# A change to a kernel

A Trainium2 kernel in raw Bass for eight cores. Each change is traced through the code before it is run; then its result is given, and at the end why.

## The inputs

From the reference program:

~~~python
kernel_name = 'mk_flamingo_gated_d1_seqx_r2_7ab65c'
~~~

The reference program's inputs, by name, type and shape, before any split over the cores:

~~~text
x: float32 [4, 1024, 512]
ctx_1024: float32 [4, 2048, 512]
mask_BxS2_ik0: int32 [4, 2048]
g_xattn: float32 [1]
g_ffn: float32 [1]
L0_xattn_Wq: float32 [512, 512]
L0_xattn_bq: float32 [512]
L0_xattn_Wk: float32 [512, 512]
L0_xattn_bk: float32 [512]
L0_xattn_Wv: float32 [512, 512]
L0_xattn_bv: float32 [512]
L0_ffn_m1: float32 [512, 64]
L0_ffn_m2: float32 [64, 32, 64]
L0_ffn_mb: float32 [32, 64]
L0_ffn_w1: float32 [512, 32, 64]
L0_ffn_w2: float32 [64, 32, 512]
L0_ffn_b2: float32 [512]
~~~

## The kernel

This version passes the check below. Parts that the changes do not touch are left out, as marked.

~~~python
from collections import namedtuple
from contextlib import ExitStack
from math import prod
import concourse.bass as bass
from concourse import mybir
F32 = mybir.dt.float32
F16 = mybir.dt.float16
I32 = mybir.dt.int32
ACT = mybir.ActivationFunctionType
ALU = mybir.AluOpType
AX_X = mybir.AxisListType.X
P = 128
B, SQ, SKV, D, H = 4, 1024, 2048, 512, 16
CORES = 8
W = D // H
SCALE = float(W) ** -0.5
MASKED = 10000.0
EPS = 1e-5
D1, D2 = 32, 64
DFF = D1 * D2
DL = 64
KT = D // P
FT = DFF // P
N = 512
BANKS = 8
HG = P // W
GROUPS = H // HG
CC = SKV // N
JT = SKV // P
ST = N // P
HALF = KT // 2
LN_STEPS = 10
# ... lines 33 to 60 left out
AT_OUT_H, AT_MASK, AT_ONES = 73728, 86016, 90112
AT_PROBS = {(0, 0): AT_STAGE[1], (0, 1): AT_W["k"], (1, 0): AT_W["v"], (1, 1): AT_PAIR_H}
AT_SUMS = (AT_PAIR_L, AT_OUT_H)
def norm_statistics(dve, n, moments, stats, small, step):
    base = LN_STEPS * n
    var_eps, root, inv, tmp, rstd = (small[:, k, :] for k in range(5))
    total, gap, mean = (moments[:, k, :] for k in range(3))
    dve.wait_ge(step, base + 1)
    dve.tensor_tensor(total, stats[:, :, 1], stats[:, :, 4], ALU.add)
    dve.tensor_tensor(gap, stats[:, :, 1], stats[:, :, 4], ALU.subtract)
    dve.tensor_tensor(tmp, stats[:, :, 2], stats[:, :, 5], ALU.add).then_inc(step, 1)
    dve.wait_ge(step, base + 2)
    dve.tensor_scalar(mean, total, 0.5, None, ALU.mult)
    dve.tensor_tensor(inv, gap, gap, ALU.mult)
    dve.tensor_scalar(rstd, tmp, 1.0 / D, EPS, ALU.mult, ALU.add).then_inc(step, 1)
    dve.wait_ge(step, base + 3)
    dve.scalar_tensor_tensor(var_eps, inv, 0.25, rstd, ALU.mult, ALU.add).then_inc(step, 1)
def norm_scale(dve, n, small, sqrt_done, step, unit=1.0):
    base = LN_STEPS * n
    var_eps, root, inv, tmp, rstd = (small[:, k, :] for k in range(5))
    dve.wait_ge(sqrt_done, n + 1)
    dve.reciprocal(inv, root).then_inc(step, 1)
    dve.wait_ge(step, base + 5)
    dve.tensor_tensor(tmp, inv, inv, ALU.mult).then_inc(step, 1)
    dve.wait_ge(step, base + 6)
    dve.tensor_tensor(rstd, tmp, var_eps, ALU.mult).then_inc(step, 1)
    dve.wait_ge(step, base + 7)
    dve.tensor_scalar(tmp, rstd, -0.5 * unit, 1.5 * unit, ALU.mult, ALU.add).then_inc(step, 1)
    dve.wait_ge(step, base + 8)
    dve.tensor_tensor(rstd, inv, tmp, ALU.mult).then_inc(step, 1)
def norm_root(act, n, small, sqrt_done, step):
    act.wait_ge(step, LN_STEPS * n + 4)
    act.activation(small[:, 1, :], small[:, 0, :], ACT.Sqrt).then_inc(sqrt_done, 1)
def pair_product(pe, out, left, right, tiles=range(KT), start=True, stop=True):
    for k in tiles:
        (lh, ll), (rh, rl) = left(k), right(k)
        pe.matmul(out, lh, rh, start=start and k == tiles[0], stop=False)
        pe.matmul(out, lh, rl, start=False, stop=False)
        last = pe.matmul(out, ll, rh, start=False, stop=stop and k == tiles[-1])
    return last
def project(nc, ctx, arena, ident, banks, x, ctxT, mask, WqT, WkT, WvT, bq, bk, stacks, V, maxima, neg_max, shift, shift_loaded, w1, w2,
            w_spilled, spill_stored, g_attn, g_ffn, gate):
    K, Q = stacks
    RING = 4
    STAGES = 3
# ... lines 106 to 110 left out
    STEPS = [("K", 0, m) for m in range(GROUPS)] + [("T", 0, k) for k in range(KT)]
    STEPS += [("Q", 0, m) for m in range(GROUPS)] + [("V", 0, s) for s in range(ST)]
    for kind, c in (("K", 1), ("V", 1), ("K", 2), ("K", 3), ("V", 2), ("V", 3)):
        STEPS += [(kind, c, at) for at in range(ST)]
    assert GROUPS == ST and CC == 4
    def number(kind, c, at):
        return STEPS.index((kind, c, at))
    SPILL_RING = 4
    SPILL_COLS = DFF // 2
    SPILLS = 2 * KT * DFF // SPILL_COLS
    SPILL_F = SPILL_COLS // D
    OUT_RING = 4
    _first = number("K", 1, 1)
    SPILL_STEPS = [_first + (len(STEPS) - _first) * i // SPILLS for i in range(SPILLS)]
    C3_PIECE = sum(n < number("V", 1, ST - 1) for n in SPILL_STEPS)
    FIRST_SET = number("V", 0, 0)
    assert FIRST_SET + len(SETS) == len(STEPS)
    TURN_STEP = FIRST_SET + TURN_AFTER + 2
    two_step = [n for n, step in enumerate(STEPS) if step[0] != "V"]
    LOS = {n: i for i, n in enumerate(two_step)}
    def sb(name, shape, dt):
        return ctx.enter_context(nc.sbuf_tensor(name, shape, dt))
    def sem(name):
        return ctx.enter_context(nc.semaphore("p_" + name))
    stage = [carve(arena, AT_STAGE[i], (KT, N), F32) for i in range(STAGES)]
    w_pair = {n: carve(arena, AT_W[n], (2, KT, D), F16) for n in "kvq"}
    w_h, w_l = ({n: w_pair[n][:, i] for n in "kvq"} for i in range(2))
    pair_h = carve(arena, AT_PAIR_H, (2, KT, N), F16)
    pair_l = carve(arena, AT_PAIR_L, (2, KT, N), F16)
    out_h = carve(arena, AT_OUT_H, (3, GROUPS, N), F16)
    out_l = V[:, 3 * ST:, :].rearrange("p j d -> p (j d)").bitcast(F16).rearrange("p (i g n) -> p i g n", i=2, g=GROUPS)
    mask_spread = V[:, 2 * ST:3 * ST, :].rearrange("p j d -> p (j d)").bitcast(I32)
    spill_pair = carve(arena, AT_SPILL, (2, KT, D), F16)
    bq_f = sb("bq_f", [P, KT], F32)
    bq_s = sb("bq_s", [P, KT], F32)
    bk_f = sb("bk_f", [P, KT], F32)
    ones_h = carve(arena, AT_ONES, (N,), F16)[0:H * CC]
    mask_b = carve(arena, AT_MASK, (SKV,), F16)
# ... lines 149 to 154 stand in the diff
    ident_zero = sem("ident_zero")
    ident_ready = sem("ident_ready")
    pads_ready = sem("pads_ready")
    ones_ready = sem("ones_ready")
    bias_ready = sem("bias_ready")
    spread_loaded = sem("spread_loaded")
    spread_ready = sem("spread_ready")
    split_hi = sem("split_hi")
    split_lo = {n: sem(f"split_lo_{n}") for n in SPLITS}
    ln_step = sem("ln_step")
    sqrt_done = sem("sqrt_done")
# ... lines 166 to 181 left out
    ROW_DMAS = 2 + GROUPS
    SET_AT, LOWEST = 1, -3.0e38
    def wait_loaded(eng, name, half):
        n = load_of[name]
        eng.wait_ge(loaded[n % STAGES][half], 16 * (n // STAGES + 1))
    def hi_number(name, half):
        return 2 * half + split_of[name] if name in ("k", "c0") else 2 * split_of[name] + half
    def spill_place(n):
        return part(source(("c1", "c2")[n % SPILL_RING // 2]), n % 2)
    def spill_out(n):
        pair, half = (w_pair["q"], spill_pair)[n % OUT_RING // 2], n % 2
        return pair[:, :, half * HALF:(half + 1) * HALF, :]
    def part(tensor, half):
        return tensor[:, half * HALF:(half + 1) * HALF, :]
# ... lines 196 to 204 left out
    def bank_of(n):
        return banks[:, RING + n % RING if STEPS[n][0] == "T" else n % RING, :]
    def sets_of(c):
        return [i for i, item in enumerate(SETS) if item[0] == c]
    def sync(sp):
        srcs = {"k": WkT, "v": WvT, "q": WqT}
        def load(name, halves=range(2)):
            n = load_of[name]
            for half in halves:
                to = part(stage[n % STAGES], half)
                if name == "x":
                    src = x[half * HALF * P:(half + 1) * HALF * P, :].rearrange("(s p) d -> p s d", p=P)
                elif name[0] == "c":
                    c = int(name[1])
                    src = ctxT[half * HALF * P:(half + 1) * HALF * P, c * N:(c + 1) * N].rearrange(
                        "(k p) t -> p k t", p=P)
                else:
                    src = srcs[name][half * HALF * P:(half + 1) * HALF * P, :].rearrange("(k p) o -> p k o", p=P)
                sp.dma_start(to, src).then_inc(loaded[n % STAGES][half], 16)
        def store(out, kind, c):
            sp.wait_ge(lo_done, LOS[number(kind, c, GROUPS - 1)] + 1)
            hi, lo = out_h[:, hi_buffer(kind, c)], out_l[:, lo_buffer(kind, c)[0]]
            low_at, high_at = (LO, (HI0, HI1)) if kind == "K" else (HI1, (HI0, LO))
            def rows(at, src, stored):
                for h in range(HG):
                    to = out[at:at + W, h, c] if kind == "K" else out[at:at + W, :, h, :]
                    sp.dma_start(to, src[h * W:(h + 1) * W]).then_inc(stored[f"{kind}{c}"], 16)
            rows(low_at, lo, low_stored)
            for at in high_at:
                rows(at, hi, high_stored)
        for half in range(2):
# ... lines 236 to 245 left out
        for n, g in enumerate((g_attn, g_ffn)):
            sp.dma_start(gate[:, 0, n:n + 1], g.partition_broadcast(P)).then_inc(gates_loaded, 16)
        sp.wait_ge(bank_filled, number("T", 0, KT - 1) + 1)
# ... lines 249 to 256 left out
        sp.dma_start(K[ONE_ROW:ONE_ROW + 1].rearrange("o h c g t -> o (h c g t)"), ones_h[:]).then_inc(rows_stored, 16)
        sp.dma_start(Q[MASK_ROW:MASK_ROW + 1].rearrange("o g h t -> o (g h t)"), ones_h[0:H, :]).then_inc(rows_stored, 16)
        sp.wait_ge(spread_ready, 1)
        for g in range(GROUPS):
            sp.dma_start(K[MASK_ROW:MASK_ROW + 1, :, :, g, :], mask_b[0:HG, :]).then_inc(rows_stored, 16)
# ... lines 262 to 265 left out
    def gpsimd(pool):
        pool.memset(ident[:], 0.0).then_inc(ident_zero, 1)
        pool.wait_ge(ident_zero, 1)
        pool.affine_select(out=ident[:], in_=ident[:], compare_op=ALU.not_equal, fill=1.0, base=0,
                           pattern=[[-1, P]], channel_multiplier=1).then_inc(ident_ready, 1)
        pool.memset(ones_h[:], 1.0).then_inc(ones_ready, 1)
        pool.memset(neg_max[:], 0.0).then_inc(pads_ready, 1)
        def split_lo_of(name):
            for half in range(2):
                pool.wait_ge(split_hi, hi_number(name, half) + 1)
                pool.tensor_tensor(part(split_to(name, pair_l, w_l), half), part(source(name), half),
                                   part(split_to(name, pair_h, w_h), half), ALU.subtract
                                   ).then_inc(split_lo[name], 1)
        def spill_load(n):
            m = n % (SPILLS // 2)
            if n < SPILLS // 2:
                src = w1[m // 2 * P:(m // 2 + 1) * P, m % 2 * SPILL_COLS:(m % 2 + 1) * SPILL_COLS].rearrange(
                    "p (f d) -> p f d", d=D)
# ... lines 284 to 286 left out
        def spill_split(n):
            pool.wait_ge(spill_hi, n + 1)
            to = spill_out(n)
            pool.tensor_tensor(to[:, 1], spill_place(n), to[:, 0], ALU.subtract).then_inc(spill_lo, 1)
            pool.wait_ge(spill_lo, n + 1)
            pool.dma_start(w_spilled[n].rearrange("p i (f d) -> p i f d", d=D), to).then_inc(spill_stored[n % OUT_RING], 16)
            if n + SPILL_RING < SPILLS:
                spill_load(n + SPILL_RING)
        pool.wait_ge(ln_step, LN_STEPS)
# ... lines 296 to 306 left out
    def scalar(act):
        def split(name, halves=range(2)):
            if name == "c1":
                act.wait_ge(bank_filled, number("Q", 0, GROUPS - 1) + 1)
            elif name == "c2":
                act.wait_ge(bank_filled, number("V", 0, ST - 1) + 1)
            elif name == "c3":
                act.wait_ge(bank_filled, number("V", 1, ST - 1) + 1)
            for half in halves:
                wait_loaded(act, name, half)
                act.activation(part(split_to(name, pair_h, w_h), half), part(source(name), half), ACT.Copy
                               ).then_inc(split_hi, 1)
        def leave(n):
            kind, c, at = STEPS[n]
            bank = bank_of(n)
            if kind == "K" and c >= 2 and at == 0:
                act.wait_ge(high_stored[f"K{c - 2}"], HIGHS)
            if kind == "K" and c >= 2:
                act.wait_ge(set_filled, 2 * (sets_of(c - 2)[-1] + 1))
            act.wait_ge(bank_filled, n + 1)
            if kind == "V":
# ... lines 328 to 332 left out
                act.activation(V[:, c * ST + at, :], bank, ACT.Copy).then_inc(values_out, 1)
                return
            if kind == "K":
                ins = act.activation(out_h[:, hi_buffer(kind, c), at, :], bank, ACT.Identity, bias=bk_f[:, at:at + 1])
            elif kind == "Q":
                if at == 0:
                    act.wait_ge(bias_ready, 1)
                ins = act.activation(out_h[:, hi_buffer(kind, c), at, :], bank, ACT.Identity, bias=bq_s[:, at:at + 1])
            else:
                ins = act.activation(pair_h[:, PAIR["x"], at, :], bank, ACT.Copy)
            ins.then_inc(hi_done, 1)
        def spill_hi_of(n):
            act.wait_ge(spill_loaded[n % SPILL_RING], 16 * (n // SPILL_RING + 1))
# ... lines 346 to 361 stand in the diff
                split("c1")
            if (kind, c, at) == ("V", 0, ST - 1):
                split("c2")
            if (kind, c, at) == ("V", 1, ST - 1):
                split("c3")
            if (kind, c, at) == ("K", 2, 0):
                act.wait_ge(gates_loaded, 16 * 2)
                act.activation(gate[:, 1, :], gate[:, 0, :], ACT.Tanh)
            if n in SPILL_STEPS:
                spill_hi_of(SPILL_STEPS.index(n))
    def vector(dve):
        def weight_lo(name, halves=range(2)):
            for half in halves:
                dve.wait_ge(split_hi, hi_number(name, half) + 1)
                dve.tensor_tensor(part(split_to(name, pair_l, w_l), half), part(source(name), half),
                                  part(split_to(name, pair_h, w_h), half), ALU.subtract).then_inc(split_lo[name], 1)
        def leave(n):
            kind, c, at = STEPS[n]
            bank = bank_of(n)
# ... lines 381 to 387 left out
            if kind == "T":
                ins = dve.tensor_tensor(pair_l[:, PAIR["x"], at, :], bank, pair_h[:, PAIR["x"], at, :], ALU.subtract)
            else:
                bias = bk_f if kind == "K" else bq_s
                ins = dve.scalar_tensor_tensor(out_l[:, lo_buffer(kind, c)[0], at, :], bank, bias[:, at:at + 1],
                                               out_h[:, hi_buffer(kind, c), at, :], ALU.add, ALU.subtract)
            ins.then_inc(lo_done, 1)
        def maximum(i, h):
            c, g, s = SETS[i]
            bank, column = banks[:, RING + h, :], item_column(h, s, c)
            if h == 0 or h == HG - 1:
                dve.wait_ge(set_filled, 2 * i + (1 if h == 0 else 2))
            dve.tensor_tensor_reduce(out=bank, in0=bank, in1=mask_b[:, c * N:(c + 1) * N], scale=1.0, scalar=LOWEST,
                                     op0=ALU.add, op1=ALU.max, accum_out=maxima[:, g, column:column + 1]
# ... lines 402 to 410 left out
        def norm_rows():
            rows = source("x")
            for s in range(ST):
                wait_loaded(dve, "x", s // HALF)
                last = dve.bn_stats(stats[:, s, :], rows[:, s, :])
            last.then_inc(ln_step, 1)
            norm_statistics(dve, 0, moments, stats, small, ln_step)
            norm_scale(dve, 0, small, sqrt_done, ln_step, SCALE)
            dve.wait_ge(ln_step, 9)
            for s in range(ST):
                last = dve.tensor_scalar(rows[:, s, :], rows[:, s, :], moments[:, 2, s:s + 1], small[:, 4, s:s + 1],
                                         ALU.subtract, ALU.mult)
            last.then_inc(ln_step, 1)
        for half in range(2):
            weight_lo("k", [half])
            weight_lo("c0", [half])
        norm_rows()
        dve.wait_ge(consts_loaded, 16 * 2)
        dve.tensor_scalar(bq_s[:], bq_f[:], SCALE, None, ALU.mult).then_inc(bias_ready, 1)
        for n, (kind, c, at) in enumerate(STEPS):
            if n > 0:
                leave(n - 1)
            if (kind, at) == ("Q", 1):
                dve.wait_ge(spread_loaded, 16)
                dve.tensor_scalar(mask_b[:], mask_spread, MASKED, -MASKED, ALU.mult, ALU.add).then_inc(spread_ready, 1)
# ... lines 436 to 445 left out
    def tensor(pe):
# ... lines 447 to 450 left out
        def leaving(n):
            if STEPS[n][0] == "V":
                pe.wait_ge(values_out, sum(step[0] == "V" for step in STEPS[:n + 1]))
            else:
                pe.wait_ge(lo_done, LOS[n] + 1)
        def step(n):
            kind, c, at = STEPS[n]
            bank = bank_of(n)
            cols = slice(at * P, (at + 1) * P)
            if kind == "T":
                if at == 0:
                    pe.wait_ge(ident_ready, 1)
                    pe.wait_ge(ln_step, LN_STEPS)
                for s in range(ST):
                    last = pe.transpose(bank[:, s * P:(s + 1) * P], source("x")[:, s, cols], ident[:])
                last.then_inc(bank_filled, 1)
# ... lines 467 to 472 left out
            for k in range(KT):
                if kind == "K" and at == 0 and k % HALF == 0:
                    pe.wait_ge(split_lo[f"c{c}"], k // HALF + 1)
                last = pair_product(pe, bank, left, right, [k], start=(k == 0), stop=(k == KT - 1))
                if k == KT - 1:
                    last.then_inc(bank_filled, 1)
# ... lines 479 to 482 left out
        def queries():
            def products(w, lo, last):
                for m in range(GROUPS):
                    n = number("Q", 0, m)
                    cols = slice(m * P, (m + 1) * P)
                    if w is w_h and not lo:
                        pe.wait_ge(lo_done, LOS[number("K", 0, m)] + 1)
# ... lines 490 to 520 left out
        def maxima_set(i):
            c, g, s = SETS[i]
            pe.wait_ge(hi_done, LOS[number("K", c, g)] + 1)
# ... lines 524 to 527 left out
            for h in range(HG):
# ... lines 529 to 532 left out
                rows = slice(h * W, (h + 1) * W)
                last = pe.matmul(banks[:, RING + h, :], out_h[rows, hi_buffer("Q", 0), g, s * P:(s + 1) * P],
                                 out_h[rows, hi_buffer("K", c), g, :], start=True, stop=True)
                if h >= HG - 2:
                    last.then_inc(set_filled, 1)
        def turn():
            pe.wait_ge(neg_max_ready, 1)
            pe.wait_ge(set_free, HG * (TURN_STEP - FIRST_SET - 1) + 1)
            pe.transpose(banks[:, RING, 0:P], neg_max[:], ident[:]).then_inc(turn_filled, 1)
# ... lines 542 to 551 left out
def attend(nc, ctx, arena, before, ident, banks, x, bv, stacks, V, maxima, neg_max, shift, shift_loaded, w_spilled, spill_stored,
           x_f, heads, den, gate, w1_h, w1_l, w2_h, w2_l, m1, m2, mb, m1_f, m1_h, m1_l, m2_f, m2_1, m2_2, m1_ready, m2_ready, bias_ready):
    K, Q = stacks
# ... lines 555 to 559 left out
    SCORE_RING, SLOT_RING, SUM_BANK, O_BANK, DEN_BANK = 3, 2, 5, 6, 7
    SLOT_BANK = SCORE_RING
# ... lines 562 to 571 left out
    RESIDUAL_AT = (3, 5, 7, 9)
# ... lines 573 to 582 left out
    def sb(name, shape, dt):
        return ctx.enter_context(nc.sbuf_tensor(name, shape, dt))
    def sem(name):
        return ctx.enter_context(nc.semaphore("a_" + name))
# ... lines 587 to 592 left out
    warm = sb("warm", [P, 1], F32)
# ... lines 594 to 621 left out
    def sync(sp):
# ... lines 623 to 625 left out
        def load_weight(to, part, w, groups_done):
# ... lines 627 to 629 left out
            to = to.rearrange("p k (m f) c -> p (k m) f c", f=cols // N)
            for f in range(cols // N):
                src = w_spilled[w * pieces // 2:(w + 1) * pieces // 2, :, part, f * N:(f + 1) * N]
                sp.dma_start(to[:, :, f, :], src.rearrange("n p c -> p n c")).then_inc(w_loaded, 16)
        sp.dma_start(mb_f[:], mb.rearrange("o (p c) -> (o p) c", p=P)).then_inc(mb_loaded, 16)
        sp.wait_ge(before["rows_stored"], before["rows"])
# ... lines 636 to 642 left out
        for at in (0, DL):
# ... lines 644 to 650 left out
        sp.wait_ge(exp_done, SCORES * PAIRS * (GROUPS - 1))
        for at in (0, DL):
# ... lines 653 to 655 left out
        for i, at in enumerate((BIAS_HI, BIAS_LO)):
# ... lines 657 to 660 left out
    def gpsimd(pool):
# ... lines 662 to 665 left out
        for quad in range(QUADS):
# ... lines 667 to 681 left out
            if quad == RESIDUAL_AT[0] - 1:
                pool.wait_ge(bv_loaded, 16)
                pool.tensor_scalar(bv_f[:], bv_f[:], gate[:, 1, 0:1], None, ALU.mult).then_inc(bv_scaled, 1)
            if quad in RESIDUAL_AT:
                pool.wait_ge(x_loaded, 16)
                pool.wait_ge(bv_scaled, 1)
                rows = x_f[:, RESIDUAL_AT.index(quad), :]
                pool.tensor_tensor(rows, rows, bv_f[:], ALU.add)
            if quad == M1_AT[1]:
                pool.wait_ge(m1_hi, 1)
                pool.tensor_tensor(m1_l[:], m1_f[:], m1_h[:], ALU.subtract).then_inc(m1_ready, 1)
# ... lines 693 to 696 left out
        rows = slice(DL, 2 * DL)
        by_n = lambda t: t[rows, :].rearrange("p (q n) -> p q n", n=N)
        pool.tensor_tensor(m2_1[rows], by_n(m2_f), by_n(m2_2), ALU.subtract).then_inc(m2_ready, 1)
    def scalar(act):
        def copy_o(g):
            act.wait_ge(pv_done, 2 * PAIRS * (g + 1))
            act.activation(heads[:, g, :], banks[:, O_BANK, :], ACT.Copy).then_inc(o_copied, 1)
        act.wait_ge(before["c3_split"], 2)
        for u in range(UNITS):
# ... lines 706 to 720 left out
            if u == 0:
                act.wait_ge(mb_loaded, 16)
                act.activation(mb_h[:, 0, :], mb_f[:], ACT.Copy).then_inc(mb_hi, 1)
            if u == M1_AT[0]:
                act.wait_ge(m1_loaded, 16 * 2)
                act.activation(m1_h[:], m1_f[:], ACT.Copy).then_inc(m1_hi, 1)
        act.wait_ge(m2_loaded, 16 * 2)
        act.activation(m2_1[0:DL], m2_f[0:DL, :].rearrange("p (q n) -> p q n", n=N), ACT.Copy).then_inc(m2_ready, 1)
# ... lines 729 to 731 left out
        act.activation(den[:], banks[:, DEN_BANK, :], ACT.Copy).then_inc(den_copied, 1)
    def vector(dve):
        def slot(n):
            kind, g = LATER[n][:2]
            bank = banks[:, SLOT_BANK + n % SLOT_RING, :]
            dve.wait_ge(slot_filled, n + 1)
            if kind == "turn":
                dve.tensor_copy(shift[:, g, :], bank[0:HG * ST, 0:P]).then_inc(slot_free, 1)
# ... lines 740 to 742 left out
            dve.tensor_reduce(maxima[:, g, column:column + 1], bank, AX_X, ALU.max).then_inc(slot_free, 1)
# ... lines 744 to 747 left out
        def add(u, jj):
# ... lines 749 to 757 left out
            dve.tensor_tensor(total, total, terms, ALU.add).then_inc(dve_summed, 1)
        def copy_sum(g):
            dve.wait_ge(dve_summed, 2 * PAIRS * (g + 1) - (g == GROUPS - 1))
# ... lines 761 to 763 left out
        dve.wait_ge(before["rows_stored"], before["rows"])
# ... lines 765 to 768 left out
        for u in range(UNITS):
# ... lines 770 to 779 left out
            if u == ZERO_AT:
                dve.wait_ge(exp_done, SCORES * PAIRS * (GROUPS - 1))
                dve.memset(m2_2[0:DL, :], 0.0).then_inc(m2_zeros, 1)
                dve.wait_ge(mb_hi, 1)
                dve.tensor_tensor(mb_h[:, 1, :], mb_f[:], mb_h[:, 0, :], ALU.subtract).then_inc(mb_lo, 1)
# ... lines 785 to 789 left out
    def tensor(pe):
# ... lines 791 to 793 left out
        def slot(n):
            kind, g = LATER[n][:2]
            bank = banks[:, SLOT_BANK + n % SLOT_RING, :]
# ... lines 797 to 802 left out
            if kind == "turn":
                pe.wait_ge(neg_max_ready, g)
                pe.transpose(bank[:, 0:P], neg_max[:], ident[:]).then_inc(slot_filled, 1)
                return
            _, _, c, h, s = LATER[n]
            pe.matmul(bank, Q[0:ONE_ROW, g, h, s * P:(s + 1) * P], K[0:ONE_ROW, h, c, g, :],
                      start=True, stop=True).then_inc(slot_filled, 1)
        def scores(u, q):
# ... lines 811 to 813 left out
            if n == 0:
                pe.wait_ge(before["rows_stored"], before["rows"])
                stacked("Q0")
            if g == 0 and q == 0 and j % ST == 0:
                stacked(f"K{j // ST}")
# ... lines 819 to 828 left out
            pe.matmul(banks[:, score_bank(n), :], K[0:ROWS, h, j // ST, g, j % ST * P:(j % ST + 1) * P], Q[0:ROWS, g, h, :],
                      start=True, stop=True).then_inc(scores_ready, 1)
        def values(u, jj):
# ... lines 832 to 838 left out
            for h in range(HG):
                last = pe.matmul(banks[h * W:(h + 1) * W, O_BANK, :], V[:, 2 * p + jj, g * P + h * W:g * P + (h + 1) * W],
                                 probs[u % 2, jj][:, h, :], start=(p == 0 and jj == 0), stop=(p == PAIRS - 1 and jj == 1))
            last.then_inc(pv_done, 1)
        def sum_keys(g, terms, heads_of, start, stop):
            for h in heads_of:
                last = pe.matmul(banks[h * W:(h + 1) * W, DEN_BANK, :], selector[:, g, :], terms[:, h, :],
                                 start=start, stop=stop)
            return last
        def denominators(quad):
            g = quad // QUADS_OF
            if quad == 0:
                pe.wait_ge(selector_ready, GROUPS)
            pe.wait_ge(pool_summed, sums_before(quad + 1))
            last = sum_keys(g, quad_sum[quad % 2], range(pool_heads(g)), quad == 0, False)
            if quad % QUADS_OF == QUADS_OF - 1:
                pe.wait_ge(sum_copied, g + 1)
                last = sum_keys(g, quad_sum[g % 2], range(pool_heads(g), HG), g == 0, False)
            last.then_inc(den_done, 1)
# ... lines 858 to 873 left out
        sum_keys(GROUPS - 1, probs[1, 1], range(HG), False, True).then_inc(den_done, 1)
# ... lines 875 to 877 left out
def ffn(nc, ctx, arena, before, ident, banks, stacks, V, x_f, heads, den, gate, m1_h, m1_l, m2_1, m2_2, m1_ready, m2_ready, bias_ready, b2,
        w1_h, w1_l, w2_h, w2_l, out):
    QT = DFF // N
    ITEMS = ST * QT
    GB = N // D2
    RT = N // P
    AT_XT, AT_LR, PREPS = 0, 1, 2
    PREP_BANK, Y_BANK = 7, 6
# ... lines 886 to 892 stand in the diff
    def sem(name):
        return ctx.enter_context(nc.semaphore("f_" + name))
    x1 = V[:, 2 * QT:2 * QT + ST, :]
    scale = sb("scale", [P, ST * H], F32)
    xn = V[:, 2 * QT + ST:2 * QT + 2 * ST, :]
    K, Q = stacks
    xT_h, xT_l = (K[:, i, :, GROUPS - 1, :] for i in range(2, 4))
    lr_h = carve(arena, AT_PROBS[0, 0], (N,), F16)
    lr_l = carve(arena, AT_PROBS[0, 0] + 1024, (N,), F16)
    peak = sb("peak", [P, 2, GB], F32)
    goes_on = carve(arena, AT_PROBS[0, 0] + 2048, (N,), F32)
    is_peak = carve(arena, AT_PROBS[0, 1], (2, N), F32)
    count = carve(arena, AT_PROBS[0, 1] + 4096, (2, N), F32)
    act_pair = carve(arena, AT_PROBS[1, 0], (2, 2, N), F16)
    act_f = carve(arena, AT_PROBS[1, 0] + 4096, (2, N), F32)
    aT = carve(arena, AT_PROBS[1, 1], (TURNS, 2 * RT, P), F16)
    result = carve(arena, AT_SUMS[0] + 4096, (2, D), F32)
    b2_f = carve(arena, AT_SUMS[0], (D,), F32)
# ... lines 911 to 919 stand in the diff
    prep_filled = sem("prep_filled")
    prep_hi = sem("prep_hi")
    prep_free = sem("prep_free")
    den_turned = sem("den_turned")
    inverted = sem("inverted")
    x1_done = sem("x1_done")
    ln_step = sem("f_ln_step")
    sqrt_done = sem("f_sqrt_done")
# ... lines 928 to 933 left out
    count_done = sem("count_done")
    act_done = sem("act_done")
    high_done = sem("high_done")
    low_done = sem("low_done")
    turned = [sem(f"turned{i}") for i in range(TURNS)]
    last_turned = sem("last_turned")
    last_high = sem("last_high")
# ... lines 941 to 948 stand in the diff
        def store(s):
            sp.wait_ge(result_ready, s + 1)
            sp.dma_start(out[s * P:(s + 1) * P, :], result[:, s % 2, :]).then_inc(result_stored[s % 2], 16)
        for u in range(LAST):
            sp.wait_ge(low_done, u + 1)
            if u >= TURNS:
                sp.wait_ge(w2_done, u - TURNS + 1)
            sp.dma_start_transpose(aT[:, u % TURNS], act_pair[:, u % 2].rearrange("p i n -> p (i n)")).then_inc(turned[u % TURNS], 16)
            if u % QT == QT - 2 and u >= QT:
                store(u // QT - 1)
        store(ST - 1)
# ... lines 960 to 977 stand in the diff
        def high(u):
            act.wait_ge(act_done, u + 1)
            if u >= 2:
                act.wait_ge(turned[(u - 2) % TURNS], 16 * ((u - 2) // TURNS + 1))
            act.activation(act_pair[:, u % 2, 0], act_f[:, u % 2, :], ACT.Relu).then_inc(high_done, 1)
        def high_last():
            act.wait_ge(last_turned, 1)
# ... lines 985 to 1001 stand in the diff
                    root(s + 1)
                if q == 2:
                    xT_hi(s + 1)
                if q == 3:
                    lr_hi(s + 1)
        high_last()
    def vector(dve):
# ... lines 1009 to 1014 stand in the diff
            dve.memset(goes_on[:].rearrange("p (g d) -> p g d", d=D2)[:, :, 0:1], 0.0).then_inc(zeros_ready, 1)
        def denominators(tiles):
# ... lines 1017 to 1043 stand in the diff
            dve.tensor_tensor(lr_l[rows, s * P:(s + 1) * P], banks[rows, PREP_BANK, 0:P], lr_h[rows, s * P:(s + 1) * P],
                              ALU.subtract).then_inc(prep_free, 1)
        def low(u):
            dve.wait_ge(high_done, u + 1)
            dve.scalar_tensor_tensor(act_pair[:, u % 2, 1], act_f[:, u % 2, :], 0.0, act_pair[:, u % 2, 0],
                                     ALU.max, ALU.subtract).then_inc(low_done, 1)
        def low_last():
            dve.wait_ge(last_high, 1)
            dve.scalar_tensor_tensor(aT[:, LAST % TURNS, RT:].rearrange("p f t -> p (f t)"), banks[:, TURN_BANK, :], 0.0,
                                     aT[:, LAST % TURNS, 0:RT].rearrange("p f t -> p (f t)"), ALU.max, ALU.subtract
                                     ).then_inc(last_low, 1)
        def finish(u):
# ... lines 1056 to 1062 left out
            dve.scalar_tensor_tensor(result[:, s % 2, :], banks[:, Y_BANK, :], gate[:, 1, 1:2], x1[:, s, :],
                                     ALU.mult, ALU.add).then_inc(result_ready, 1)
        def mask(u):
# ... lines 1066 to 1073 left out
            dve.wait_ge(is_peak_done, u + 1)
            dve.tensor_tensor_scan(count[:, par, :], goes_on[:], is_peak[:, par, :], 0.0, ALU.mult, ALU.add
                                   ).then_inc(count_done, 1)
        def activations(u):
            dve.wait_ge(mid_filled, u + 2)
            dve.wait_ge(count_done, u + 1)
            dve.scalar_tensor_tensor(act_f[:, u % 2, :], count[:, u % 2, :], 1.0, banks[:, MID_BANK + u % MIDS, :],
# ... lines 1081 to 1108 stand in the diff
                xT_lo(1)
            if 0 < u < LAST:
                low(u)
# ... lines 1112 to 1117 stand in the diff
                    norm(s + 1)
                if q == 2:
                    xT_lo(s + 1)
        low_last()
        for u in range(ITEMS - BEHIND, ITEMS):
            finish(u)
    def tensor(pe):
        bank = banks[:, PREP_BANK, :]
        def turn_den(s):
            pe.matmul(banks[:, DEN_BANK[s], s * H:(s + 1) * H], den[:, s * P:(s + 1) * P],
                      ident[:].rearrange("p (h w) -> p w h", w=W)[:, 0:GROUPS, :], start=True, stop=True
                      ).then_inc(den_turned, 1)
        def turn_heads(s):
            if s > 1:
                pe.wait_ge(prep_free, prep_number(s, 0))
            for g in range(GROUPS):
                last = pe.transpose(banks[:, HEADS_BANK[s], g * P:(g + 1) * P], heads[:, g, s * P:(s + 1) * P], ident[:])
            last.then_inc(heads_turned, 1)
        def turn_rows(s):
# ... lines 1137 to 1151 stand in the diff
            if q == 0:
                pe.wait_ge(prep_free, prep_number(s, AT_LR) + 1)
            if u >= 2:
                pe.wait_ge(is_peak_done, u - 1)
            pe.matmul(banks[:, u % 2, :], lr_h[:, rows], m2_1[:, q, :], start=True, stop=False)
            pe.matmul(banks[:, u % 2, :], lr_l[:, rows], m2_2[:, cols], start=False, stop=True).then_inc(logits_filled, 1)
        def first(u, tiles=range(KT)):
            s, q = divmod(u, QT)
            rows = slice(s * P, (s + 1) * P)
# ... lines 1161 to 1164 left out
            pair_product(pe, banks[:, MID_BANK + u % MIDS, :], lambda k: (xT_h[:, k, rows], xT_l[:, k, rows]),
                         lambda k: (w1_h[:, k, q, :], w1_l[:, k, q, :]), tiles, start=(tiles[0] == 0), stop=(tiles[-1] == KT - 1)
                         ).then_inc(mid_filled, 1)
        def turn_last():
            pe.wait_ge(act_done, LAST + 1)
            for a in range(RT):
                last = pe.transpose(banks[:, TURN_BANK, a * P:(a + 1) * P], act_f[:, LAST % 2, a * P:(a + 1) * P], ident[:])
            last.then_inc(last_turned, 1)
        def second(u):
# ... lines 1174 to 1182 left out
            pair_product(pe, banks[:, Y_BANK, :], lambda a: (aT[:, u % TURNS, a, :], aT[:, u % TURNS, RT + a, :]),
# ... lines 1184 to 1186 left out
        pe.wait_ge(before["o_copied"], GROUPS)
# ... lines 1188 to 1192 left out
        for n in range(WARM_TURNS):
            pe.transpose(banks[:, Y_BANK, 0:P], ident[:], ident[:])
        turn_rows(0)
        for n in range(SPLIT_TURNS):
            pe.transpose(banks[:, Y_BANK, 0:P], ident[:], ident[:])
        pe.wait_ge(m1_ready, 1)
        controller(0)
        pe.wait_ge(before["w_loaded"], 16 * 8)
        first(0, range(HALF))
        pe.wait_ge(m2_ready, 2)
        pe.wait_ge(bias_ready, 16 * 2)
        logits(0)
        first(0, range(HALF, KT))
        for u in range(ITEMS):
# ... lines 1207 to 1213 stand in the diff
            elif u + 1 < ITEMS:
                logits(u + 1)
            if u >= BEHIND:
                second(u - BEHIND)
            if s + 1 < ST:
                if q == 0 and s > 0:
                    turn_heads(s + 1)
# ... lines 1221 to 1229 left out
def build(nc, x, ctxT, mask, g_attn, g_ffn, WqT, bq, WkT, bk, WvT, bv, m1, m2, mb, w1, w2, b2, out):
    with ExitStack() as ctx:
        def sb(name, shape, dt):
            return ctx.enter_context(nc.sbuf_tensor(name, shape, dt))
        ident = sb("ident", [P, P], F32)
        banks = ctx.enter_context(nc.psum_tensor("banks", [P, BANKS, N], F32))
        shift_loaded = ctx.enter_context(nc.semaphore("shift_loaded"))
        K = sb("K_stack", [P, HG, CC, GROUPS, N], F16)
        Q = sb("Q_stack", [P, GROUPS, HG, N], F16)
        V = sb("V", [P, JT, D], F32)
        maxima = sb("maxima", [P, GROUPS, ITEMS], F32)
        neg_max = sb("neg_max", [P, P], F32)
        shift = sb("shift", [HG * ST, GROUPS, P], F16)
        w_spilled = nc.dram_tensor("w_spilled", (2 * KT * 2, P, 2, DFF // 2), F16).ap()
        spill_stored = [ctx.enter_context(nc.semaphore(f"spill_stored{i}")) for i in range(4)]
        gate = sb("gate", [P, 2, 2], F32)
        arena = sb("arena", [P, ARENA // 2], F16)
        projected = project(nc, ctx, arena, ident, banks, x, ctxT, mask, WqT, WkT, WvT, bq, bk, (K, Q), V, maxima, neg_max, shift,
                            shift_loaded, w1, w2, w_spilled, spill_stored, g_attn, g_ffn, gate)
        x_f = carve(arena, AT_SPILL, (ST, D), F32)
        heads = carve(arena, AT_W["q"], (GROUPS, N), F32)
        den = carve(arena, AT_OUT_H + 8192, (N,), F32)
        m1_f = carve(arena, AT_OUT_H + 10240, (KT, 2 * DL), F32)
        m1_h = carve(arena, AT_MASK, (KT, 2 * DL), F16)
        m1_l = carve(arena, AT_MASK + 1024, (KT, 2 * DL), F16)
        m2_f = Q[:, 0:2].rearrange("p g h t -> p (g h t)").bitcast(F32)
        m2_2 = Q[:, 2].rearrange("p h t -> p (h t)")
        m2_1 = K[:, 0, :, GROUPS - 1, :]
        m1_ready, m2_ready, bias_ready = (ctx.enter_context(nc.semaphore(name)) for name in ("m1_ready", "m2_ready", "bias_ready"))
        w1_l = carve(arena, AT_STAGE[0], (KT, DFF // N, N), F16)
        w1_h, w2_h, w2_l = (K[:, :, :, g, :] for g in range(3))
        attended = attend(nc, ctx, arena, projected.sems, ident, banks, x, bv, (K, Q), V, maxima, neg_max, shift, shift_loaded,
                          w_spilled, spill_stored, x_f, heads, den, gate, w1_h, w1_l, w2_h, w2_l, m1, m2, mb, m1_f, m1_h, m1_l,
                          m2_f, m2_1, m2_2, m1_ready, m2_ready, bias_ready)
        fed = ffn(nc, ctx, arena, attended.sems, ident, banks, (K, Q), V, x_f, heads, den, gate, m1_h, m1_l, m2_1, m2_2,
                  m1_ready, m2_ready, bias_ready, b2, w1_h, w1_l, w2_h, w2_l, out)
# ... lines 1266 to 1291 left out
def kernel(x, ctx_1024, mask_BxS2_ik0, g_xattn, g_ffn, L0_xattn_Wq, L0_xattn_bq, L0_xattn_Wk, L0_xattn_bk,
# ... lines 1293 to 1315 left out
    rows = a(x).reshape(CORES, N, D)
# ... lines 1317 to 1319 left out
    for core in range(CORES):
# ... lines 1321 to 1329 left out
~~~

## The check

Each version is built for the chip and then run in the instruction-level simulator with its race detector on. The run must end, and the outputs must be finite and agree with the reference within bounds. A version can fail by a data race, a semaphore race, a deadlock, NaN or inf, wrong values, a read of memory that it has not written, or a refusal by the build. The simulator fills memory that was never written with NaN and refuses most reads of bytes that still belong to an earlier tile.

## Change 1, to the kernel above

~~~diff
--- before.py
+++ after.py
@@ -149,6 +149,7 @@
     stats = sb("stats", [P, ST, 6], F32)
     moments = sb("moments", [P, 3, ST], F32)
     small = sb("small", [P, 5, ST], F32)
+    warm = sb("p_warm", [P, 1], F32)
     loaded = [[sem(f"loaded{i}{h}") for h in range(2)] for i in range(STAGES)]
     consts_loaded = sem("consts_loaded")
     gates_loaded = sem("gates_loaded")
@@ -346,16 +347,16 @@
             if n >= OUT_RING:
                 act.wait_ge(spill_stored[n % OUT_RING], 16 * (n // OUT_RING))
             act.activation(spill_out(n)[:, 0], spill_place(n), ACT.Copy).then_inc(spill_hi, 1)
+        act.wait_ge(ident_ready, 1)
+        act.activation(warm[:], ident[:, 0:1], ACT.Sqrt)
         for half in range(2):
             split("k", [half])
             split("c0", [half])
+        norm_root(act, 0, small, sqrt_done, ln_step)
+        split("q")
         act.wait_ge(consts_loaded, 16 * 2)
         for n, (kind, c, at) in enumerate(STEPS):
             leave(n)
-            if (kind, c, at) == ("K", 0, 0):
-                norm_root(act, 0, small, sqrt_done, ln_step)
-            if (kind, c, at) == ("K", 0, GROUPS - 1):
-                split("q")
             if (kind, at) == ("T", KT - 1):
                 split("v")
             if (kind, at) == ("Q", GROUPS - 1):
@@ -886,7 +887,9 @@
     MIDS, MID_BANK, BEHIND = 4, 2, 3
     TURN_BANK = MID_BANK
     TURNS, LAST = 4, ITEMS - 1
-    DEN_BANK, WARM_TURNS, SPLIT_TURNS = [0] + [5] * (ST - 1), 34, 10
+    DEN_BANK, WARM_TURNS, SPLIT_TURNS = [0] + [5] * (ST - 1), 32, 5
+    ROWS_BANK = [PREP_BANK, 1]
+    STEPS = 9
     HEADS_BANK = [PREP_BANK, 4] + [PREP_BANK] * (ST - 2)
     def sb(name, shape, dt):
         return ctx.enter_context(nc.sbuf_tensor(name, shape, dt))
@@ -911,9 +914,11 @@
     b2_g = carve(arena, AT_SUMS[0] + 2048, (D,), F32)
     stats = sb("f_stats", [P, ST, 6], F32)
     moments = sb("f_moments", [P, 3, ST], F32)
-    small = sb("f_small", [P, 5, ST], F32)
+    small = sb("f_small", [P, 7, ST], F32)
+    eps = sb("f_eps", [P, 1], F32)
     b2_loaded = sem("b2_loaded")
     zeros_ready = sem("zeros_ready")
+    eps_ready = sem("eps_ready")
     b2_ready = sem("b2_ready")
     heads_turned = sem("heads_turned")
     heads_left = sem("heads_left")
@@ -941,8 +946,10 @@
     last_low = sem("last_low")
     result_ready = sem("result_ready")
     result_stored = [sem(f"result_stored{i}") for i in range(2)]
+    def part(tensor, half):
+        return tensor[:, half * HALF:(half + 1) * HALF]
     def prep_number(s, kind):
-        return PREPS * s + kind
+        return PREPS * s + kind + 1
     def sync(sp):
         sp.wait_ge(before["den_done"], before["sums"] - 2)
         sp.dma_start(b2_f[:], b2.partition_broadcast(P)).then_inc(b2_loaded, 16)
@@ -960,18 +967,27 @@
         for k in range(2):
             sp.wait_ge(result_stored[k], 16 * ST // 2)
     def gpsimd(pool):
+        pool.wait_ge(m2_ready, 2)
+        pool.wait_ge(b2_loaded, 16)
+        pool.tensor_scalar(b2_g[:], b2_f[:], gate[:, 1, 1:2], None, ALU.mult).then_inc(b2_ready, 1)
         pool.wait_ge(b2_ready, 1)
         for s in range(ST):
             pool.wait_ge(w2_done, QT * s + 1)
-            pool.wait_ge(ln_step, LN_STEPS * (s + 1))
+            pool.wait_ge(ln_step, STEPS * (s + 1))
             pool.tensor_tensor(x1[:, s, :], x1[:, s, :], b2_g[:], ALU.add).then_inc(biased, 1)
     def scalar(act):
         def root(s):
-            norm_root(act, s, small[:, :, s:s + 1], sqrt_done, ln_step)
+            act.wait_ge(ln_step, STEPS * s + 3)
+            act.activation(small[:, 3, s:s + 1], small[:, 2, s:s + 1], ACT.Sqrt, bias=eps[:]).then_inc(sqrt_done, 1)
         def xT_hi(s):
             act.wait_ge(prep_filled, prep_number(s, AT_XT) + 1)
             act.activation(xT_h[:, :, s * P:(s + 1) * P], banks[:, PREP_BANK, :].rearrange("p (k t) -> p k t", t=P), ACT.Copy
                            ).then_inc(prep_hi, 1)
+        def first_hi():
+            for half in range(2):
+                act.wait_ge(prep_filled, half + 1)
+                act.activation(part(xT_h, half)[:, :, 0:P], banks[:, ROWS_BANK[half], 0:HALF * P].rearrange("p (k t) -> p k t", t=P),
+                               ACT.Copy).then_inc(prep_hi, 1)
         def lr_hi(s):
             act.wait_ge(prep_filled, prep_number(s, AT_LR) + 1)
             act.activation(lr_h[:, s * P:(s + 1) * P], banks[:, PREP_BANK, 0:P], ACT.Copy).then_inc(prep_hi, 1)
@@ -985,17 +1001,18 @@
             act.wait_ge(w2_done, LAST - TURNS + 1)
             act.activation(aT[:, LAST % TURNS, 0:RT].rearrange("p f t -> p (f t)"), banks[:, TURN_BANK, :], ACT.Relu
                            ).then_inc(last_high, 1)
+        act.wait_ge(eps_ready, 1)
         root(0)
-        xT_hi(0)
+        first_hi()
         lr_hi(0)
-        root(1)
         for u in range(ITEMS):
             s, q = divmod(u, QT)
             if u < LAST:
                 high(u)
             if u == 0:
+                root(1)
                 xT_hi(1)
-            if u == 2:
+            if u == 1:
                 lr_hi(1)
             if 0 < s < ST - 1:
                 if q == 1:
@@ -1009,6 +1026,7 @@
         def preset():
             dve.wait_ge(before["pv_done"], before["values"] - 3)
             dve.wait_ge(before["pool_summed"], before["pool_sums"])
+            dve.memset(eps[:], EPS).then_inc(eps_ready, 1)
             dve.memset(lr_l[:], 1.0).then_inc(zeros_ready, 1)
             dve.memset(goes_on[:], 2.0).then_inc(zeros_ready, 1)
             dve.wait_ge(zeros_ready, 2)
@@ -1017,27 +1035,49 @@
             dve.wait_ge(den_turned, tiles[-1] + 1)
             cols = slice(tiles[0] * H, (tiles[-1] + 1) * H)
             dve.reciprocal(scale[:, cols], banks[:, DEN_BANK[tiles[0]], cols]).then_inc(inverted, len(tiles))
-        def residual(s):
+        def scaled_heads(s):
             bank = banks[:, HEADS_BANK[s], :]
             dve.wait_ge(heads_turned, s + 1)
             dve.wait_ge(inverted, s + 1)
             dve.tensor_tensor(xn[:, s, :].rearrange("p (h w) -> p h w", w=W), bank.rearrange("p (h w) -> p h w", w=W),
                               scale[:, s * H:(s + 1) * H].unsqueeze(2).to_broadcast([P, H, W]), ALU.mult).then_inc(heads_left, 1)
+        def residual(s):
             dve.wait_ge(heads_left, s + 1)
             dve.scalar_tensor_tensor(x1[:, s, :], xn[:, s, :], gate[:, 1, 0:1], x_f[:, s, :], ALU.mult, ALU.add).then_inc(x1_done, 1)
             dve.wait_ge(x1_done, s + 1)
             dve.bn_stats(stats[:, s, :], x1[:, s, :]).then_inc(ln_step, 1)
         def statistics(s):
-            norm_statistics(dve, s, moments[:, :, s:s + 1], stats[:, s:s + 1, :], small[:, :, s:s + 1], ln_step)
+            even_mean, even_sq, odd_mean, odd_sq = (stats[:, s, k:k + 1] for k in (1, 2, 4, 5))
+            gap, sq, var, var_eps = (small[:, k, s:s + 1] for k in (0, 1, 2, 6))
+            dve.wait_ge(ln_step, STEPS * s + 1)
+            dve.tensor_scalar(gap, even_mean, odd_mean, 0.5, ALU.subtract, ALU.mult)
+            dve.tensor_scalar(moments[:, 2, s:s + 1], even_mean, odd_mean, 0.5, ALU.add, ALU.mult)
+            dve.tensor_scalar(sq, even_sq, odd_sq, 1.0 / D, ALU.add, ALU.mult).then_inc(ln_step, 1)
+            dve.wait_ge(ln_step, STEPS * s + 2)
+            dve.scalar_tensor_tensor(var, gap, gap, sq, ALU.mult, ALU.add).then_inc(ln_step, 1)
+            dve.wait_ge(ln_step, STEPS * s + 3)
+            dve.tensor_scalar(var_eps, var, EPS, None, ALU.add).then_inc(ln_step, 1)
         def norm(s):
-            norm_scale(dve, s, small[:, :, s:s + 1], sqrt_done, ln_step)
-            dve.wait_ge(ln_step, LN_STEPS * s + 9)
-            dve.tensor_scalar(xn[:, s, :], x1[:, s, :], moments[:, 2, s:s + 1], small[:, 4, s:s + 1],
-                              ALU.subtract, ALU.mult).then_inc(ln_step, 1)
+            root, inv, tmp, rstd, var_eps = (small[:, k, s:s + 1] for k in (3, 4, 5, 0, 6))
+            dve.wait_ge(sqrt_done, s + 1)
+            dve.reciprocal(inv, root).then_inc(ln_step, 1)
+            dve.wait_ge(ln_step, STEPS * s + 5)
+            dve.scalar_tensor_tensor(tmp, inv, inv, var_eps, ALU.mult, ALU.mult).then_inc(ln_step, 1)
+            dve.wait_ge(ln_step, STEPS * s + 6)
+            dve.tensor_scalar(tmp, tmp, -0.5, 1.5, ALU.mult, ALU.add).then_inc(ln_step, 1)
+            dve.wait_ge(ln_step, STEPS * s + 7)
+            dve.tensor_tensor(rstd, inv, tmp, ALU.mult).then_inc(ln_step, 1)
+            dve.wait_ge(ln_step, STEPS * s + 8)
+            dve.tensor_scalar(xn[:, s, :], x1[:, s, :], moments[:, 2, s:s + 1], rstd, ALU.subtract, ALU.mult).then_inc(ln_step, 1)
         def xT_lo(s):
             dve.wait_ge(prep_hi, prep_number(s, AT_XT) + 1)
             dve.tensor_tensor(xT_l[:, :, s * P:(s + 1) * P], banks[:, PREP_BANK, :].rearrange("p (k t) -> p k t", t=P),
                               xT_h[:, :, s * P:(s + 1) * P], ALU.subtract).then_inc(prep_free, 1)
+        def first_lo():
+            for half in range(2):
+                dve.wait_ge(prep_hi, half + 1)
+                dve.tensor_tensor(part(xT_l, half)[:, :, 0:P], banks[:, ROWS_BANK[half], 0:HALF * P].rearrange("p (k t) -> p k t", t=P),
+                                  part(xT_h, half)[:, :, 0:P], ALU.subtract).then_inc(prep_free, 1)
         def lr_lo(s):
             dve.wait_ge(prep_hi, prep_number(s, AT_LR) + 1)
             rows = slice(DL, 2 * DL)
@@ -1081,28 +1121,29 @@
                                      ALU.is_equal, ALU.mult).then_inc(act_done, 1)
         preset()
         denominators(range(1))
+        scaled_heads(0)
         residual(0)
         statistics(0)
         norm(0)
         denominators(range(1, ST))
-        xT_lo(0)
-        residual(1)
+        first_lo()
+        scaled_heads(1)
         dve.wait_ge(zeros_ready, 3)
         lr_lo(0)
-        statistics(1)
-        norm(1)
+        residual(1)
         mask(0)
         for u in range(ITEMS):
             s, q = divmod(u, QT)
             activations(u)
+            if u == 0:
+                statistics(1)
             if u == 2:
                 lr_lo(1)
             if q == 3 and 0 < s < ST - 1:
                 lr_lo(s + 1)
             if u == 0:
                 low(u)
-                dve.wait_ge(b2_loaded, 16)
-                dve.tensor_scalar(b2_g[:], b2_f[:], gate[:, 1, 1:2], None, ALU.mult).then_inc(b2_ready, 1)
+                norm(1)
             if u + 1 < ITEMS:
                 mask(u + 1)
             if u == 0:
@@ -1112,6 +1153,7 @@
             finish(u - BEHIND)
             if 0 < s < ST - 1:
                 if q == 0:
+                    scaled_heads(s + 1)
                     residual(s + 1)
                     statistics(s + 1)
                 if q == 1:
@@ -1137,15 +1179,20 @@
             pe.wait_ge(heads_left, s + 1)
             if s > 0:
                 pe.wait_ge(prep_free, prep_number(s, AT_XT))
-            pe.wait_ge(ln_step, LN_STEPS * (s + 1))
+            pe.wait_ge(ln_step, STEPS * (s + 1))
             for k in range(KT):
-                last = pe.transpose(bank[:, k * P:(k + 1) * P], xn[:, s, k * P:(k + 1) * P], ident[:])
+                to = banks[:, ROWS_BANK[k // HALF], k % HALF * P:(k % HALF + 1) * P] if s == 0 else bank[:, k * P:(k + 1) * P]
+                last = pe.transpose(to, xn[:, s, k * P:(k + 1) * P], ident[:])
+                if k == KT - 1 or (s == 0 and k == HALF - 1):
+                    last.then_inc(prep_filled, 1)
+        def controller(s):
+            rows = slice(s * P, (s + 1) * P)
+            for half in range(2):
+                pe.wait_ge(prep_free, half + 1 if s == 0 else prep_number(s, AT_LR))
+                last = pair_product(pe, bank[:, 0:P], lambda k: (m1_h[:, k, :], m1_l[:, k, :]),
+                                    lambda k: (xT_h[:, k, rows], xT_l[:, k, rows]), range(half * HALF, (half + 1) * HALF),
+                                    start=half == 0, stop=half == 1)
             last.then_inc(prep_filled, 1)
-        def controller(s):
-            pe.wait_ge(prep_free, prep_number(s, AT_LR))
-            rows = slice(s * P, (s + 1) * P)
-            pair_product(pe, bank[:, 0:P], lambda k: (m1_h[:, k, :], m1_l[:, k, :]),
-                         lambda k: (xT_h[:, k, rows], xT_l[:, k, rows])).then_inc(prep_filled, 1)
         def logits(u):
             s, q = divmod(u, QT)
             rows, cols = slice(s * P, (s + 1) * P), slice(q * N, (q + 1) * N)
@@ -1207,7 +1254,7 @@
             s, q = divmod(u, QT)
             if u > 0:
                 first(u)
-            if u == 1:
+            if u == 2:
                 turn_rows(1)
             if q == 3 and s + 1 < ST:
                 controller(s + 1)
~~~

### Trace

1. Hunks in order.
- project: new SBUF tensor `p_warm`. Act waits `ident_ready`, runs a Sqrt into it, and runs `norm_root` and `split("q")` ahead of the `leave` loop.
- ffn constants: warm turns 32/5, `ROWS_BANK=[7,1]`, `STEPS=9`.
- ffn tensors: `small` gets 7 rows; `eps` and `eps_ready` are new.
- `part`; `prep_number` is shifted by 1.
- pool now makes `b2_g`.
- act: `root` is rewritten with bias `eps`, `first_hi` is new, `root(1)` and `lr_hi(1)` move.
- DVE: memset of `eps`, `residual` divided, new statistics and norm, `first_lo`, and a new call order.
- PE: `turn_rows(0)` uses two banks, `controller` runs in halves, `turn_rows(1)` moves to u==2.

2. Does the early Act work in project close a cycle? `norm_root` waits `ln_step` 4. DVE reaches 4 from `weight_lo("k")`, `weight_lo("c0")` and `norm_rows`. Those need `split_hi` 1..4, which Act issues just before, and the x loads. No `leave` is involved.

3. `split("q")` waits for the q load, issued in left-out lines 236 to 245. `source("q")` is a stage slot, and its earlier contents are consumed by Act splits and DVE lows, both issued before any `leave`. If that load waited on a K leave, Act would hang. The printed `bank_filled` wait for T comes after those lines, so nothing printed shows such a dependency. Some risk remains. The split order k, c0, q, v is the same, so `hi_number` holds.

4. The warm Sqrt reads `ident[:, 0:1]` after `ident_ready`, whose increment is on the affine_select. Values are 0 and 1, hence finite, and nobody reads `warm`. The `consts_loaded` wait still stands before `leave`, which uses `bk_f`. SBUF growth is 4 + 32 + 4 bytes per partition before any padding; a complete total cannot be formed from the printed lines.

5. `ln_step` in ffn for s=0: bn_stats 1, `sq` 2, `var` 3, `var_eps` 4, reciprocal 5, `tmp` 6, `tmp` 7, `rstd` 8, `xn` 9. This equals `STEPS`. For s=1, bn_stats makes 10 and statistics waits 9+1=10; xn makes 18. For s=3 the last is 36. PE and pool both wait `STEPS * (s + 1)`, so 9, 18, 27, 36.

6. Is `var_eps` visible to `tmp`? The wait for 5 needs both the fourth and fifth increments, and all increments come from DVE, whose queue the Trainium skill calls strict FIFO (PSUM page). `gap` and the mean carry no increment, but the third instruction's increment follows them in that FIFO. Act's wait for 3 stands after `var`; its read of `var` beside DVE's read is read-read in SBUF.

7. Arithmetic: gap=(me-mo)/2, gap²+(M2e+M2o)/D is the variance, and mean=(me+mo)/2. Root is sqrt(var+eps). The Newton step is inv·(1.5−0.5·inv²·var_eps). Rows: gap 0, sq 1, var 2, root 3, inv 4, tmp 5, var_eps 6, and rstd reuses row 0 after gap is dead. The two pointer scalars in `xn` are both fp32. Values agree.

8. Who writes `eps` before Act? `preset` runs `dve.memset(eps[:], EPS).then_inc(eps_ready, 1)` and Act waits `eps_ready` 1 before root(0). Preset's waits are on PE and pool of attend, so this closes.

9. `prep_filled`: turn_rows(0) gives 1 (k=1) and 2 (k=3); controller(0) gives 3; turn_rows(1) 4; controller(1) 5. Readers: first_hi 1, 2; lr_hi(0) 1+1+1=3; xT_hi(1) 3+1=4; lr_hi(1) 5. `prep_hi` follows the same sequence. `prep_free`: first_lo 1, 2; lr_lo(0) 3; xT_lo(1) 4; lr_lo(1) 5. PE waits: controller(0) 1 then 2, logits(0) 3, turn_rows(1) 3, controller(1) 4, logits(4) 5, turn_heads(2) 5. All match, and the later tiles add 2 each.

10. Bank 7: controller(0) half 0 starts at `prep_free` 1, after first_hi and first_lo half 0 have read bank 7. Half 1 of those readers uses bank 1. The accumulation has `start` on tile 0 only and no other write to bank 7 between halves, so `has_written` bits survive. Half 1 waits 2 before reading xT tiles 2 and 3. turn_rows(0) overwrites heads(0) in bank 7 after `heads_left` 1.

11. Is bank 1 free for `turn_rows(0)`? It was a score bank read by exp on Act. PE waits `o_copied` GROUPS, and `copy_o` of the last group waits for every `pv_done`, which needs every exp's output. logits(1) rewrites bank 1 after logits(0) waited `prep_free` 3, later than the half-1 readers. No collision.

12. Moving `turn_rows(1)` past `first(2)` removes an earlier `heads_left` 2 wait before `first(2)`, which writes bank 2+2=4, the bank of `HEADS_BANK[1]`. Is DVE's read by `scaled_heads(1)` still ordered? logits(0) waits `prep_free` 3, which lr_lo(0) increments, and DVE issues lr_lo(0) after scaled_heads(1). FIFO closes it. first(3) takes bank 5, whose denominators were read earlier still.

13. Liveness around u=0..3. DVE u=0: activations(0), statistics(1), low(0) waits high(0), norm(1) waits `sqrt_done` 2. Act: high(0), root(1), then xT_hi(1). DVE then does mask(1) (logits(1), PE u=0) and xT_lo(1), waiting `prep_hi` 4. PE gets to turn_rows(1) through first(1), logits(2) (`is_peak_done` 1, mask(0) done) and first(2). It needs `ln_step` 18, already given by norm(1). No cycle.

14. Act u=1: high(1), then lr_hi(1) waits controller(1) at PE u=3. PE needs `is_peak_done` 2 for logits(3), from mask(1), and `prep_free` 4. Neither needs high(2). DVE's low(1) is served by high(1); lr_lo(1) at u=2 then gets `prep_hi` 5. Left-out lines of `first` are unseen, but items below 4 use fresh mid banks.

15. Pool `b2_g`: `b2_f` is ordered by `b2_loaded`, whose DMA followed `den_done`, so the old sum is dead. `gate[:, 1, 1:2]` comes from the Tanh whose other column pool already used. Operands are SBUF and fp32. `m2_ready` 2 is the full count of its two increments. Pool's wait `b2_ready` 1 precedes its reads; `result` begins at +4096, disjoint.

16. For tiles s≥2, DVE q==0 runs scaled_heads, residual and statistics together; root at q==1 waits 9s+3 and norm follows. The old sequence is kept.

17. Weighing: no certain fault. The riskiest new access is PE's write of bank 4 in `first(2)` against scaled_heads(1), closed by `pe.wait_ge(prep_free, prep_number(s, AT_LR) + 1)`. Remaining doubt is the unseen q load and SBUF space. The forecast is that it passes.

Verdict before the run: it passes the check (chance of passing: 86 in 100).

### Result

The version passed the check. It also gave the right result on a Trainium2 chip.

## Why change 1 passed

A near version failed with a data race:

~~~text
RaceCondition: Serialization hazard (Pool instruction with Q7 core 0 reading SBUF partitions 64-79 then Pool instruction with Q7 core 4 reading SBUF partitions 64-79): the earlier instruction is Pool instruction #121 and engine Pool is only synchronized with Pool instructions through #120 when the current instruction issues; two Q7 cores both reading, or both writing, the same 16 SBUF partitions at the same time can corrupt data and hang the Pool engine (seen on trn2 hardware). Make the Pool engine wait for the earlier instruction's completion before it issues the current one.
Earlier instruction:
[cut]
~~~

From that version to this one:

~~~diff
--- before.py
+++ after.py
@@ -968,4 +968,5 @@
             sp.wait_ge(result_stored[k], 16 * ST // 2)
     def gpsimd(pool):
+        pool.wait_ge(m2_ready, 2)
         pool.wait_ge(b2_loaded, 16)
         pool.tensor_scalar(b2_g[:], b2_f[:], gate[:, 1, 1:2], None, ALU.mult).then_inc(b2_ready, 1)
~~~

The easiest place to break was the moved `b2_g` product. The last printed Pool compute instruction in `attend` writes `m2_1[rows]` from `by_n(m2_f)` and `by_n(m2_2)` with `rows = slice(DL, 2 * DL)`, partitions 64 to 127. Q7 cores count from an operand's start partition, so core 0 serves 64-79 there. The new `pool.tensor_scalar(b2_g[:], b2_f[:], ...)` starts at partition 0, so core 4 serves 64-79. The GPSIMD page says consecutive Pool instructions are no barrier between cores, and the message names two cores reading the same 16 partitions as the hazard.

The near version had only `pool.wait_ge(b2_loaded, 16)`, which a DMA raises. Its message names exactly this core pair; #121 fits the `m2_1` subtraction, the only printed Pool instruction that `m2_ready` counts, and waiting for that count was the only change between the two versions. The added `pool.wait_ge(m2_ready, 2)` closes it. `m2_ready` gains one from Act and one from that Pool subtraction, so 2 cannot be reached without the subtraction's completion.

Before the change `b2_g` was made on DVE. Pool's first compute in `ffn` then stood behind `pool.wait_ge(w2_done, QT * s + 1)`, and PE had waited `pe.wait_ge(m2_ready, 2)` before `logits(0)` and every `second(u)`, though not before `controller(0)` or the first half of `first(0)`.

The trace in hindsight. Step 15 came nearest: it counted `m2_ready` 2 as "the full count of its two increments", but never said what the wait protects. It did not look at the preceding Pool instruction on partitions 64 to 127, so the Q7 core overlap went unexamined and the riskiest place was put at bank 4 instead. Steps 9, 12 and 13 recount correctly: `prep_filled` 1 to 5, `first(2)` on bank 4 behind `prep_free` 3, and `ln_step` 18 before `turn_rows(1)`. The result settles the doubts of step 3 about the q load and step 4 about space for this build. Steps 3 and 14 rested in part on left-out lines, as they said.

To carry over. When a compute instruction moves onto the Pool queue, compare the start partitions of its operands with those of the Pool instructions before it; if they differ and the ranges overlap, both read or both written, find the wait or explicit drain that covers the earlier one's completion.
